# A change to a kernel

A Trainium2 kernel in Tile for eight cores. Each change is traced through the code before it is run; then its result is given, and at the end why.

## The inputs

From the reference program:

~~~python
kernel_name = 'mk_xattn_ffn_d2_seqx_r4_e7418e'
~~~

The reference program's inputs, by name, type and shape, before any split over the cores:

~~~text
x: bfloat16 [8, 512, 256]
ctx_768: bfloat16 [8, 1024, 192]
L0_xattn_w_q: bfloat16 [256, 1024]
L0_xattn_w_kv: bfloat16 [192, 2048]
L0_xattn_w_out: bfloat16 [1024, 256]
L0_xattn_b_out: bfloat16 [256]
L0_ffn_Wr: bfloat16 [256, 8]
L0_ffn_br: bfloat16 [8]
L0_ffn_W1: bfloat16 [8, 256, 256]
L0_ffn_b1: bfloat16 [8, 256]
L0_ffn_W2: bfloat16 [8, 256, 256]
L0_ffn_b2: bfloat16 [8, 256]
L1_xattn_q_w: bfloat16 [256, 256]
L1_xattn_q_b: bfloat16 [256]
L1_xattn_k_w: bfloat16 [256, 192]
L1_xattn_k_b: bfloat16 [256]
L1_xattn_v_w: bfloat16 [256, 192]
L1_xattn_v_b: bfloat16 [256]
L1_xattn_o_w: bfloat16 [256, 256]
L1_xattn_o_b: bfloat16 [256]
L1_ffn_W_in: bfloat16 [256, 1024]
L1_ffn_b_in: bfloat16 [1024]
L1_ffn_W_out: bfloat16 [1024, 256]
L1_ffn_b_out: bfloat16 [256]
~~~

## The kernel

This version passes the check below. Parts that the changes do not touch are left out, as marked.

~~~python
import concourse.bass as bass
from concourse import mybir
from concourse.masks import make_identity
F32 = mybir.dt.float32
BF = mybir.dt.bfloat16
I32 = mybir.dt.int32
U32 = mybir.dt.uint32
I16 = mybir.dt.int16
AF = mybir.ActivationFunctionType
ALU = mybir.AluOpType
AX = mybir.AxisListType.X
MAGIC = 12582912.0
GROUPS = [list(range(8))]
def input_shard_spec():
    b8 = ("core_a", "core_b", "hbm")
    return {"x": (b8, None, None), "ctx_768": (b8, None, None)}
PE = mybir.EngineType.PE
ACT = mybir.EngineType.Activation
DVE = mybir.EngineType.DVE
POOL = mybir.EngineType.Pool
def head_of(g, hh, m):
    return 8 * g + (m // 2) * 4 + hh * 2 + m % 2
# ... lines 23 to 28 stand in the diff
    def ps(self, shape, dt=F32, name="f"):
        return self.pp.tile(shape, dt, tag="f", name=name, bufs=2)
    def load(self):
        nc, cp, wp, ins = self.nc, self.cp, self.wp, self.ins
        self.ident = cp.tile([128, 128], BF, name="ident")
        make_identity(nc, self.ident[:])
        self.mhalf = cp.tile([128, 1], F32, name="mhalf")
        nc.gpsimd.memset(self.mhalf[:], -0.5)
        self.wz = cp.tile([128, 512], BF, name="wz")
        nc.vector.memset(self.wz[:], 0.0)
        z = cp.tile([128, 1], F32, name="zero1")
        nc.vector.memset(z[:], 0.0)
        z2 = wp.tile([128, 1], F32, name="zero2")
        nc.scalar.activation(z2[:], z[:], AF.Exp)
        self.c = [cp.tile([128, 4, 192], BF, name=f"c_sb{h}") for h in range(2)]
        self.c2 = [cp.tile([128, 4, 2, 64], BF, name=f"c2_{h}") for h in range(2)]
        self.x = [cp.tile([128, 2, 256], BF, name=f"x_sb{b}") for b in range(2)]
        xv = ins["x"][0].rearrange("(l t m) d -> m l t d", t=4, m=4)
        cv = ins["ctx_768"][0].rearrange("(p j) d -> p j d", j=8)
        wkv = ins["L0_xattn_w_kv"]
        wqv = ins["L0_xattn_w_q"].rearrange("(k p) f -> p k f", p=128)
        self.wq = [cp.tile([128, 2, 512], BF, name=f"wq{h}", tag=f"wq{h}") for h in range(2)]
        self.wkv0 = [[cp.tile([128, 512], BF, name=f"w{m}0{h}", tag=f"w{m}0{h}") for h in range(2)] for m in range(2)]
        self.wkv1 = [[cp.tile([128, 512], BF, name=f"w{m}1{h}", tag=f"w{m}1{h}") for h in range(2)] for m in range(2)]
        def ldkv(eng, m, h):
            cs = slice(m * 1024 + h * 512, m * 1024 + h * 512 + 512)
# ... lines 55 to 72 stand in the diff
            return t
        self.bout0 = bcast("bout0", "L0_xattn_b_out")
        self.wout = cp.tile([128, 8, 256], BF, name="wout", tag="wout")
        nc.sync.dma_start(out=self.wout[:], in_=ins["L0_xattn_w_out"].rearrange("(k p) f -> p k f", p=128))
        self.wr = cp.tile([128, 2, 8], BF, name="wr")
        nc.sync.dma_start(out=self.wr[:], in_=ins["L0_ffn_Wr"].rearrange("(k p) f -> p k f", p=128))
        self.br = cp.tile([1, 8], BF, name="br")
        nc.sync.dma_start(out=self.br[:], in_=ins["L0_ffn_br"][:].unsqueeze(0))
        self.w1nat = {}
        for nm in ("q", "v", "o"):
            n = 256 if nm in "qo" else 192
            t = cp.tile([128, 2, n], BF, name=f"l1{nm}w")
            nc.sync.dma_start(out=t[:], in_=ins[f"L1_xattn_{nm}_w"].rearrange("(k p) f -> p k f", p=128))
            self.w1nat[nm] = t
# ... lines 87 to 90 left out
        for t, key in ((self.qbp, "L1_xattn_q_b"), (self.vbp, "L1_xattn_v_b")):
            for b in range(2):
                for a in range(2):
                    src = ins[key][:].rearrange("(g a b c) -> a b c g", g=2, a=2, b=2)[a, b]
                    nc.sync.dma_start(out=t[b * 64 + a * 32:b * 64 + a * 32 + 32, :], in_=src, allow_slow_non_contiguous=True)
        self.win = cp.tile([128, 2, 1024], BF, name="win", tag="win")
        nc.sync.dma_start(out=self.win[:], in_=ins["L1_ffn_W_in"].rearrange("(k p) f -> p k f", p=128))
        self.wo2 = cp.tile([128, 8, 256], BF, name="wo2")
        nc.sync.dma_start(out=self.wo2[:], in_=ins["L1_ffn_W_out"].rearrange("(k p) f -> p k f", p=128))
        self.bin = cp.tile([128, 8], BF, name="bin")
        nc.sync.dma_start(out=self.bin[:], in_=ins["L1_ffn_b_in"][:].rearrange("(t p) -> p t", p=128), allow_slow_non_contiguous=True)
        self.bo2 = bcast("bo2", "L1_ffn_b_out")
    def constants(self):
        nc, cp, wp = self.nc, self.cp, self.wp
# ... lines 105 to 107 left out
        nc.gpsimd.memset(self.onesr[:], 0.0)
        for r in (0, 64):
            nc.gpsimd.memset(self.onesr[r:r + 1, :], 1.0)
        self.ones2 = cp.tile([128, 128], BF, name="ones2")
        nc.gpsimd.memset(self.ones2[:], 0.0)
        for r in (0, 64):
            nc.gpsimd.memset(self.ones2[r:r + 2, :], 1.0)
        self.onesf = cp.tile([1, 128], F32, name="onesf")
        nc.gpsimd.memset(self.onesf[:], 1.0)
        m8 = wp.tile([128, 8], F32, name="m8")
        nc.vector.tensor_reduce(m8[:], self.ident[:].rearrange("p (s d) -> p s d", d=16), axis=AX, op=ALU.max)
        self.mask = cp.tile([128, 4], F32, name="mask")
        nc.vector.tensor_tensor(self.mask[:], m8[:, 0:4], m8[:, 4:8], op=ALU.add)
        self.b1 = cp.tile([128, 2, 256], BF, name="b1g")
# ... lines 122 to 127 stand in the diff
        nc.gpsimd.tensor_copy(self.brf[:], self.br[:])
        self.qbf = cp.tile([128, 2], F32, name="qbf")
        self.vbf = cp.tile([128, 2], F32, name="vbf")
        nc.gpsimd.tensor_copy(self.qbf[:], self.qbp[:])
        nc.gpsimd.tensor_copy(self.vbf[:], self.vbp[:])
        self.vbq = cp.tile([128, 256], BF, name="vbq")
# ... lines 134 to 143 stand in the diff
                nc.gpsimd.tensor_tensor(self.xb[b][:, i, :], self.x[b][:, i, :], self.bout0[:], op=ALU.add)
        self.wop = cp.tile([128, 2, 2, 4, 2, 16], BF, name="wop")
        for f in range(2):
            for b in range(2):
                nc.gpsimd.tensor_copy(self.wop[:, f, b].rearrange("p m t d -> p t m d"),
                                      self.w1nat["o"][:, f, b * 128:(b + 1) * 128].rearrange("p (t m d) -> p t m d", t=2, m=4))
    def alloc(self):
        cp = self.cp
        self.xT = [cp.tile([128, 2, 256], BF, name=f"xT{b}") for b in range(2)]
        self.cT0 = cp.tile([128, 1024], BF, name="cT0")
        self.cT1 = cp.tile([128, 1024], BF, name="cT1")
        self.qT = [[cp.tile([128, 256], BF, name=f"qT{h}{b}", tag=f"qT{h}{b}") for b in range(2)] for h in range(8)]
        self.kT = [cp.tile([128, 1024], BF, name=f"kT{h}", tag=f"kT{h}") for h in range(8)]
        self.va = [[cp.tile([128, 4, 4, 65], BF, name=f"va{q}{c}", tag=f"va{q}{c}") for c in range(2)] for q in range(4)]
        for q in range(4):
# ... lines 159 to 172 stand in the diff
        self.owT = cp.tile([128, 2, 256], BF, name="owT")
        self.oT = [[cp.tile([128, 128], BF, name=f"oT{b}{g}") for g in range(4)] for b in range(2)]
        self.x2n = cp.tile([128, 4, 256], F32, name="x2n")
# ... lines 176 to 182 stand in the diff
        for i, x in enumerate(xs):
            st = wp.tile([128, 6], F32, name="ln_st")
            nc.vector.bn_stats(st[:], x)
            nc.vector.bn_aggr(mv[:, i, :], st[:])
        rs = wp.tile([128, n], F32, name="ln_rs")
# ... lines 188 to 196 stand in the diff
        for i, s in enumerate(src):
            for k in range(nk):
                for h in range(2):
                    r = slice(h * 64, h * 64 + 64)
                    nc.tensor.transpose(ps[h][:, k, i, :], s[r, k * 128:(k + 1) * 128], self.ident[r, h * 64:h * 64 + 64])
# ... lines 202 to 211 stand in the diff
            for d in range(2):
                nc.vector.tensor_copy(self.c2[h][:, :, d, :], self.c[h][:, :, 128:192])
        for e, dst in ((0, self.cT0), (1, self.cT1)):
            p = self.ps([128, 1024], BF, name="ctp")
            for j in range(8):
                src = self.c[j // 4][:, j % 4, 0:128] if e == 0 else self.c2[j // 4][:, j % 4, :, :].rearrange("p a b -> p (a b)")
                nc.tensor.transpose(p[:, j * 128:(j + 1) * 128], src, self.ident[:])
            if e == 0:
                nc.vector.tensor_copy(dst[:], p[:])
            else:
                nc.scalar.copy(dst[:], p[:])
    def warm(self, n):
        nc = self.nc
        p = self.pp.tile([128, 2, 512], F32, tag="s", name="warm", bufs=2)
        for i in range(n):
            nc.tensor.matmul(p[:, i % 2, :], self.wz[:, 0:128], self.wz[:], start=True, stop=True, skip_group_check=True)
    def mm64(self, outs, items):
        nc = self.nc
        first = True
        for i, parts in enumerate(items):
            for l, r, dup in ((p[0], p[1], p[2]) for p in parts if p[2]):
                for h, (lh, rh) in enumerate((l, r)):
                    rows = slice(h * 64, h * 64 + 64)
                    nc.tensor.matmul(outs[h][i], lh[rows], rh[rows], start=first, stop=False, skip_group_check=True)
                first = False
        begun = not first
        for i, parts in enumerate(items):
            full = [p for p in parts if not p[2]]
            for h in range(2):
                for n, p in enumerate(full):
                    nc.tensor.matmul(outs[h][i], p[h][0], p[h][1], start=not begun and i == 0 and n == 0, stop=n == len(full) - 1, skip_group_check=True)
    def l0_q(self, hp, blocks):
        nc = self.nc
        w = self.wq[hp // 4]
        cs = slice((hp % 4) * 128, (hp % 4) * 128 + 128)
        if len(blocks) == 1:
            b = blocks[0]
            p = self.ps([128, 256], name="qp")
            for k in range(2):
                nc.tensor.matmul(p[:], w[:, k, cs], self.xT[b][:, k, :], start=k == 0, stop=k == 1)
            nc.vector.tensor_copy(self.qT[hp][b][:], p[:])
            return
        ps = [self.ps([128, 256], name="qp") for _ in range(2)]
# ... lines 255 to 260 stand in the diff
        w0, w1 = self.wkv0[0][hp // 4], self.wkv1[0][hp // 4]
        sl = [slice(0, 512), slice(512, 1024)]
        ps = [self.ps([128, 512], name="kp") for _ in range(2)]
        self.mm64([[p[:]] for p in ps], [[tuple((w0[:, cs], self.cT0[:, c]) for c in sl) + (False,),
                                          tuple((w1[:, cs], self.cT1[:, c]) for c in sl) + (True,)]])
        nc.vector.tensor_copy(self.kT[hp][:, sl[0]], ps[0][:])
        if act:
            nc.scalar.copy(self.kT[hp][:, sl[1]], ps[1][:])
        else:
            nc.vector.tensor_copy(self.kT[hp][:, sl[1]], ps[1][:])
    def l0_v(self, q, c):
        nc = self.nc
        cs = slice((q % 2) * 256, (q % 2) * 256 + 256)
        w0, w1 = self.wkv0[1][q // 2], self.wkv1[1][q // 2]
        js = [[slice((4 * c + 2 * h + i) * 128, (4 * c + 2 * h + i + 1) * 128) for i in range(2)] for h in range(2)]
        ps = [self.ps([128, 2, 256], name="vp") for _ in range(2)]
        self.mm64([[p[:, i, :] for i in range(2)] for p in ps],
                  [[tuple((self.cT0[:, js[h][i]], w0[:, cs]) for h in range(2)) + (False,),
                    tuple((self.cT1[:, js[h][i]], w1[:, cs]) for h in range(2)) + (True,)] for i in range(2)])
        for h in range(2):
            nc.vector.tensor_copy(self.va[q][c][:, 2 * h:2 * h + 2, :, 0:64], ps[h][:].rearrange("p j (h d) -> p j h d", h=4))
    def scores(self, unit, k):
        nc = self.nc
        layer, pr, b = unit
        s = self.pp.tile([128, 2, 2, 256], F32, tag="s", name="sc", bufs=2)
        for jj in range(2):
            js = slice((2 * k + jj) * 128, (2 * k + jj + 1) * 128)
            for hh in range(2):
                r = slice(hh * 64, hh * 64 + 64)
                if layer == 0:
                    kk, qq = self.kT[pr][r, js], self.qT[pr][b][r, :]
                else:
                    kk, qq = self.vT[pr // 4][r, js], self.q1[pr // 4][b][r, pr % 4, :]
                nc.tensor.matmul(s[:, hh, jj, :], kk, qq, start=True, stop=True, skip_group_check=True)
        return s
    def expo(self, unit, s):
        pt = self.wp.tile([128, 2, 2, 256], BF, name="pt", bufs=5)
        self.nc.scalar.activation(pt[:], s[:], AF.Exp, scale=0.125 if unit[0] == 0 else 0.25)
        return pt
    def av(self, unit, k, pt):
        nc, wp = self.nc, self.wp
        layer, pr, b = unit
        dv = 64 if layer == 0 else 16
        if k == 0:
            self.acc = self.pp.tile([128, 2, 512], F32, tag="acc", name="acc", bufs=1)
        acc = self.acc
        w = 2 * (dv + 1)
        for hh in range(2):
            for jj in range(2):
                j = 2 * k + jj
                for t in range(2):
                    for rg in range(2):
                        r = slice(rg * 64, rg * 64 + 64)
                        if layer == 0:
                            v = self.va[pr // 2][j // 4][r, j % 4, (pr % 2) * 2 + hh, :]
                        else:
                            v = self.ka[j][r, (pr // 4) * 8 + hh * 4 + pr % 4, :]
                        o = hh * w + t * (dv + 1)
                        nc.tensor.matmul(acc[:, rg, o:o + dv + 1], pt[r, hh, jj, t * 128:(t + 1) * 128], v,
                                         start=(k == 0 and hh == 0 and jj == 0 and t == 0), stop=k == 3, skip_group_check=True)
# ... lines 321 to 335 stand in the diff
            o = self.ao1[b][h0 // 4][:, h0 % 4::2, :, :].rearrange("p h t d -> p t h d")
# ... lines 337 to 360 stand in the diff
        nc, wp = self.nc, self.wp
        p = self.ps([128, 2], name="xrp")
        for k in range(2):
            nc.tensor.matmul(p[:, k:k + 1], self.xr[0:1, k * 128:(k + 1) * 128], self.onesf[0:1, 0:1], start=True, stop=True, skip_group_check=True)
        self.xrT = wp.tile([128, 2], F32, name="xrT")
        nc.vector.tensor_copy(self.xrT[:], p[:])
    def route1(self):
        nc, wp, ins = self.nc, self.wp, self.ins
        p = self.ps([1, 8], name="rt")
        for k in range(2):
            nc.tensor.matmul(p[:], self.xrT[:, k:k + 1], self.wrf[:, k, :], start=k == 0, stop=k == 1)
        sc = wp.tile([1, 8], F32, name="rsc")
        nc.vector.tensor_tensor(sc[:], p[:], self.brf[:], op=ALU.add)
        mx = wp.tile([1, 8], F32, name="rmx")
# ... lines 375 to 389 stand in the diff
        for e in range(2):
# ... lines 391 to 397 stand in the diff
    def moe2(self, b):
        nc, wp = self.nc, self.wp
# ... lines 400 to 411 stand in the diff
        for m in range(4):
# ... lines 413 to 418 stand in the diff
        nc = self.nc
        ps = [self.ps([128, 256], name="q1p") for _ in range(2)]
        gs = [slice(g * 128, (g + 1) * 128) for g in range(2)]
        self.mm64([[p[:]] for p in ps], [[tuple((self.qwT[:, k, g], self.x3T[b][:, k, :]) for g in gs) + (False,) for k in range(2)]])
        for g in range(2):
            for m in range(4):
                nc.vector.tensor_scalar(self.q1[g][b][:, m, :], ps[g][:], self.qbf[:, g:g + 1], self.mask[:, m:m + 1], op0=ALU.add, op1=ALU.mult)
    def l1_wT(self, nm):
        nc = self.nc
        w = self.w1nat[nm]
        p = self.ps([128, 2, 256], BF, name="wtp")
        es = ((0, 0), (1, 128)) if nm == "q" else ((0, 0), (1, 64))
        for e, c0 in es:
            for f in range(2):
                nc.tensor.transpose(p[:, e, f * 128:(f + 1) * 128], w[:, f, c0:c0 + 128], self.ident[:])
        for e in range(2):
            for g in range(2):
                if nm == "q":
                    d, r = self.qwT[:, e, g * 128:(g + 1) * 128], slice(0, 128)
                elif e == 0:
# ... lines 439 to 445 left out
    def l1_vT(self, g):
# ... lines 447 to 450 left out
        self.mm64([[p[:]] for p in ps], [[tuple((self.vwT0[:, cs], self.cT0[:, c]) for c in sl) + (False,),
                                          tuple((self.vwT1[:, cs], self.cT1[:, c]) for c in sl) + (True,)]])
        for h in range(2):
            nc.vector.tensor_scalar(self.vT[g][:, sl[h]], ps[h][:], self.vbf[:, g:g + 1], None, op0=ALU.add)
    def l1_ka(self, c):
# ... lines 456 to 458 left out
        self.mm64([[p[:, i, :] for i in range(2)] for p in ps],
                  [[tuple((self.cT0[:, js[h][i]], self.vwT0[:]) for h in range(2)) + (False,),
                    tuple((self.cT1[:, js[h][i]], self.vwT1[:]) for h in range(2)) + (True,)] for i in range(2)])
        for h in range(2):
            for i in range(2):
                nc.vector.tensor_tensor(self.ka[4 * c + 2 * h + i][:, :, 0:16], ps[h][:, i, :].rearrange("p (h d) -> p h d", h=16),
                                        self.vbq[:].rearrange("p (h d) -> p h d", h=16), op=ALU.add)
    def l1_owT(self):
        nc = self.nc
        p = self.ps([128, 2, 256], BF, name="wop_p")
        for f in range(2):
            for b in range(2):
                nc.tensor.transpose(p[:, b, f * 128:(f + 1) * 128], self.wop[:, f, b].rearrange("p m t d -> p (m t d)"), self.ident[:])
        nc.vector.tensor_copy(self.owT[:], p[:])
    def winT_(self, q):
        nc = self.nc
        if q == 0:
            self.winT = [self.cp.tile([128, 4, 256], BF, name=f"winT{i}", tag=f"wq{i}") for i in range(2)]
        p = self.ps([128, 4, 256], BF, name="wip")
        for i in range(4):
            for k in range(2):
# ... lines 480 to 508 stand in the diff
        self.x3, self.xn4, self.x3b = (
            [t[:, i, :] for t in [cp.tile([128, 2, 256], F32, name=f"{nm}{h}", tag=f"{tg}{h}") for h in range(2)] for i in range(2)]
            for nm, tg in (("x3", "x1"), ("xn4", "x2"), ("x3b", "xb")))
        self.am4 = cp.tile([128, 4], F32, name="am4")
    def winq_(self, k):
        nc = self.nc
        p = self.ps([128, 1024], BF, name="wqp")
        for f in range(8):
            nc.tensor.transpose(p[:, f * 128:(f + 1) * 128], self.wqi[f // 2][:, f % 2, k * 128:(k + 1) * 128], self.ident[:])
        for h in range(2):
            nc.vector.tensor_copy(self.winq[k][h][:], p[:, h * 512:(h + 1) * 512])
    def post1a(self, b, g):
        nc = self.nc
        p = self.ps([128, 128], F32, name="o1t")
        for h in range(4):
            for m in range(4):
                r = slice(m * 32, m * 32 + 32)
                nc.tensor.matmul(p[r, h * 32:h * 32 + 32], self.ao1[b][g][r, h, :, :].rearrange("p t d -> p (t d)"), self.ident[r, m * 32:m * 32 + 32],
                                 start=True, stop=True, tile_position=(m * 32, m * 32), skip_group_check=True)
        nc.vector.tensor_copy(self.oT[b][g][:], p[:])
    def post1b(self, g):
        nc, wp = self.nc, self.wp
        p = self.ps([128, 256], name="op1")
# ... lines 532 to 540 stand in the diff
        nc.vector.tensor_reduce(m[:], am, axis=AX, op=ALU.max)
        p = self.ps([1, 128], name="gm_p")
        nc.tensor.transpose(p[:], m[:], self.identf[:])
        mine = cp.tile([1, 1], F32, name=f"gm_mine{tag}")
        nc.vector.tensor_reduce(mine[:], p[:], axis=AX, op=ALU.max)
        every = cp.tile([1, 8, 1], F32, name=f"gm_every{tag}")
        with tc.collective(replica_groups=GROUPS, shared_outs=[every[:]], sems=1) as cc:
            (recv,) = cc.sems
            inc = cc.remote_dma_broadcast_einops(every[:], mine[:], remote_sem=recv, repeat="R p f -> S p R f")
            cc.wait_inc(recv, inc, acquire=[every[:]])
        p = self.ps([128, 8], name="gm_b")
        nc.tensor.matmul(p[:], self.onesf[:], every[:, :, 0], start=True, stop=True)
        g = wp.tile([128, 1], F32, name="gm_g")
        nc.vector.tensor_reduce(g[:], p[:], axis=AX, op=ALU.max)
        nc.vector.tensor_scalar(g[:], g[:], 1e-8, None, op0=ALU.max)
        sc = cp.tile([128, 1], F32, name=f"gm_sc{tag}")
        nc.vector.reciprocal(sc[:], g[:])
        nc.vector.tensor_scalar(sc[:], sc[:], 32767.0, None, op0=ALU.mult)
        inv = cp.tile([128, 1], F32, name=f"gm_inv{tag}")
        nc.vector.tensor_scalar(inv[:], g[:], 1.0 / 32767.0, None, op0=ALU.mult)
        return sc, inv
    def ffn(self):
        nc, wp, cp, tc = self.nc, self.wp, self.cp, self.tc
        self.warm(self.W_X)
        sc, inv = self.gmax(self.am4[:], "x")
        xqT = [cp.tile([128, 2, 256], BF, name=f"xqT{b}") for b in range(2)]
        for b in range(2):
            q = []
            for i in range(2):
                xi = wp.tile([128, 256], I16, name="xi", bufs=4)
                nc.vector.tensor_scalar(xi[:], self.xn4[2 * b + i], sc[:, 0:1], None, op0=ALU.mult)
# ... lines 572 to 574 left out
            self.to_T(q, xqT[b][:], 2)
        sin = cp.tile([128, 8], F32, name="sin")
        nc.vector.tensor_scalar(sin[:], self.wamax[:, 0, :], inv[:, 0:1], None, op0=ALU.mult)
        hid = [cp.tile([128, 512], F32, name=f"hid{f}", tag=f"kT{f}") for f in range(8)]
        hm = cp.tile([128, 8], F32, name="hm")
        for fp in range(4):
            p = self.pp.tile([128, 2, 512], F32, tag="s", name="fp", bufs=2)
            for h in range(2):
# ... lines 583 to 587 left out
                nc.vector.tensor_reduce(hm[:, f:f + 1], hid[f][:], axis=AX, op=ALU.max, apply_absolute_value=True)
        self.warm(self.W_H)
        sc, inv = self.gmax(hm[:], "h")
        hb = []
        for f in range(8):
            hi = wp.tile([128, 512], I16, name="hi", bufs=4)
            if f % 3 == 2:
                nc.scalar.activation(hi[:], hid[f][:], AF.Copy, scale=sc[:, 0:1])
            else:
                nc.vector.tensor_scalar(hi[:], hid[f][:], sc[:, 0:1], None, op0=ALU.mult)
# ... lines 598 to 600 left out
            elif f in (1, 4):
                nc.scalar.copy(b[:], hi[:])
            else:
                nc.vector.tensor_copy(b[:], hi[:])
            hb.append(b)
        ot = [cp.tile([128, 256], BF, name=f"ot{t}") for t in range(4)]
        every = [cp.tile([128, 8, 256], BF, name=f"every{t}", tag=tg) for t, tg in enumerate(("evA", "evB", "wout", "win"))]
        po = [self.ps([128, 256], name=f"fo{t}") for t in range(2)] + [self.pp.tile([128, 2, 512], F32, tag="s", name="fo_s", bufs=2)[:, t, 0:256] for t in range(2)]
        po[0], po[1] = po[0][:], po[1][:]
        for f in range(8):
            for t in range(4):
                nc.tensor.matmul(po[t], hb[f][:, t * 128:(t + 1) * 128], self.wo2q[:, f, :], start=f == 0, stop=f == 7, skip_group_check=True)
        for t in range(4):
            nc.vector.scalar_tensor_tensor(ot[t][:], po[t], inv[:, 0:1], self.x3b[t], op0=ALU.mult, op1=ALU.add)
            with tc.collective(replica_groups=GROUPS, shared_outs=[every[t][:]], sems=1) as cc:
                (recv,) = cc.sems
                inc = cc.remote_dma_broadcast_einops(every[t][:], ot[t][:], remote_sem=recv, repeat="R p f -> S p R f")
# ... lines 618 to 696 stand in the diff
                pts[i] = self.expo(units[i // 4], s.pop(i))
            if 0 <= i - lag < n:
                self.av(units[(i - lag) // 4], (i - lag) % 4, pts.pop(i - lag))
            for fn, a, k in F.pop(i, []):
                fn(*a, **k)
        assert not F, F
        self.ffn()
def kernel(tc, ins, outs):
    with tc.sbuf_pool(name="cp", bufs=1) as cp, tc.sbuf_pool(name="wp", bufs=2) as wp, tc.psum_pool(name="pp", bufs=1) as pp:
        Net(tc, ins, outs, cp, wp, pp).run()
~~~

## The check

Each version is built for the chip and then run in the instruction-level simulator with its race detector on. The run must end, and the outputs must be finite and agree with the reference within bounds. A version can fail by a data race, a semaphore race, a deadlock, NaN or inf, wrong values, a read of memory that it has not written, or a refusal by the build. The simulator fills memory that was never written with NaN and refuses most reads of bytes that still belong to an earlier tile. Tile gives a tile its slot at its first write; tiles of one tag take their slots in the order in which the code first writes them, while other ready work may be reordered; a deadlock over slots is found when the kernel is built.

## Change 1, to the kernel above

~~~diff
--- before.py
+++ after.py
@@ -23,6 +23,8 @@
 class Net:
     W_X = 16
     W_H = 14
+    NB = 3
+    LEAD = {1: (3, 5), 2: (7, 8, 10, 12), 3: (14, 15), 4: (17, 19, 21, 23), 5: (25, 26), 6: (27, 28, 30, 32), 7: (34, 35)}
     def __init__(self, tc, ins, outs, cp, wp, pp):
         self.tc, self.nc, self.ins, self.out = tc, tc.nc, ins, outs[0]
         self.cp, self.wp, self.pp = cp, wp, pp
@@ -55,18 +57,18 @@
             eng.dma_start(out=self.wkv0[m][h][:], in_=wkv[0:128, cs])
             for o in (0, 64):
                 eng.dma_start(out=self.wkv1[m][h][o:o + 64, :], in_=wkv[128:192, cs])
-        for m in range(4):
-            nc.scalar.dma_start(out=self.x[0][m * 32:m * 32 + 32, :, :], in_=xv[m][:, 0:2, :])
         for h in range(2):
             nc.sync.dma_start(out=self.c[h][:], in_=cv[:, h * 4:h * 4 + 4, :])
+        for m in range(4):
+            (nc.gpsimd if m < 2 else nc.scalar).dma_start(out=self.x[0][m * 32:m * 32 + 32, :, :], in_=xv[m][:, 0:2, :])
+        ldkv(nc.sync, 0, 0)
         nc.scalar.dma_start(out=self.wq[0][:], in_=wqv[:, :, 0:512])
-        ldkv(nc.sync, 0, 0)
+        ldkv(nc.sync, 1, 0)
         for m in range(4):
-            nc.scalar.dma_start(out=self.x[1][m * 32:m * 32 + 32, :, :], in_=xv[m][:, 2:4, :])
-        ldkv(nc.scalar, 1, 0)
+            nc.gpsimd.dma_start(out=self.x[1][m * 32:m * 32 + 32, :, :], in_=xv[m][:, 2:4, :])
         ldkv(nc.sync, 0, 1)
+        nc.sync.dma_start(out=self.wq[1][:], in_=wqv[:, :, 512:1024])
         ldkv(nc.sync, 1, 1)
-        nc.sync.dma_start(out=self.wq[1][:], in_=wqv[:, :, 512:1024])
         def bcast(name, key):
             t = cp.tile([128, 256], BF, name=name)
             nc.sync.dma_start(out=t[:], in_=ins[key][:].partition_broadcast(128))
@@ -122,6 +124,12 @@
         self.b2 = cp.tile([128, 256], BF, name="b2g")
         nc.gpsimd.memset(self.b1[:], 0.0)
         nc.gpsimd.memset(self.b2[:], 0.0)
+        self.ao1 = [[cp.tile([128, 4, 2, 16], BF, name=f"ao1_{b}{g}") for g in range(4)] for b in range(2)]
+        self.ka = [cp.tile([128, 16, 17], BF, name=f"ka{j}") for j in range(8)]
+        for j in range(8):
+            nc.gpsimd.memset(self.ka[j][:, :, 16:17], 1.0)
+    def constants1(self):
+        nc, cp = self.nc, self.cp
         self.wrf = cp.tile([128, 2, 8], F32, name="wrf")
         nc.gpsimd.tensor_copy(self.wrf[:], self.wr[:])
         self.brf = cp.tile([1, 8], F32, name="brf")
@@ -134,10 +142,6 @@
         for g in range(2):
             nc.gpsimd.tensor_copy(self.vbq[:, g * 128:(g + 1) * 128].rearrange("p (b a c) -> p b a c", b=2, a=2),
                                   self.vb[:, g * 128:(g + 1) * 128].rearrange("p (a b c) -> p b a c", b=2, a=2))
-        self.ao1 = [[cp.tile([128, 4, 2, 16], BF, name=f"ao1_{b}{g}") for g in range(4)] for b in range(2)]
-        self.ka = [cp.tile([128, 16, 17], BF, name=f"ka{j}") for j in range(8)]
-        for j in range(8):
-            nc.gpsimd.memset(self.ka[j][:, :, 16:17], 1.0)
         self.xb = [cp.tile([128, 2, 256], F32, name=f"xb{b}", tag=f"xb{b}") for b in range(2)]
         for b in range(2):
             for i in range(2):
@@ -159,14 +163,14 @@
             for c in range(2):
                 self.nc.gpsimd.memset(self.va[q][c][:, :, :, 64:65], 1.0)
         self.den = cp.tile([128, 2, 8, 2, 4], F32, name="den")
-        self.ao = [cp.tile([128, 2, 1024], BF, name=f"ao{b}") for b in range(2)]
+        self.ao = [[cp.tile([128, 2, 512], BF, name=f"ao{b}{h}") for h in range(2)] for b in range(2)]
         self.x1 = [cp.tile([128, 2, 256], F32, name=f"x1{b}", tag=f"x1{b}") for b in range(2)]
         self.x2 = [cp.tile([128, 2, 256], F32, name=f"x2{b}", tag=f"x2{b}") for b in range(2)]
         self.x2b = [cp.tile([128, 2, 256], F32, name=f"x2b{b}") for b in range(2)]
         self.x2T = [cp.tile([128, 2, 256], BF, name=f"x2T{b}") for b in range(2)]
         self.x3T = [cp.tile([128, 2, 256], BF, name=f"x3T{b}") for b in range(2)]
-        self.W1 = cp.tile([128, 2, 2, 256], BF, name="W1g")
-        self.W2 = cp.tile([128, 2, 2, 256], BF, name="W2g")
+        self.W1 = [cp.tile([128, 2, 256], BF, name=f"W1g{e}") for e in range(2)]
+        self.W2 = [cp.tile([128, 2, 256], BF, name=f"W2g{e}") for e in range(2)]
         self.qwT = cp.tile([128, 2, 256], BF, name="qwT")
         self.vwT0 = cp.tile([128, 256], BF, name="vwT0")
         self.vwT1 = cp.tile([128, 256], BF, name="vwT1")
@@ -176,7 +180,7 @@
         self.x2d = self.tc.dram_tile([512, 256], F32, name="x2d")
         self.vT = [cp.tile([128, 1024], BF, name=f"vT{g}") for g in range(2)]
         self.q1 = [[cp.tile([128, 4, 256], BF, name=f"q1_{g}{b}") for b in range(2)] for g in range(2)]
-    def layernorm(self, xs, outs_):
+    def ln_stats(self, xs):
         nc, wp = self.nc, self.wp
         n = len(xs)
         mv = wp.tile([128, n, 2], F32, name="ln_mv")
@@ -188,9 +192,10 @@
         ve = wp.tile([128, n], F32, name="ln_ve")
         nc.gpsimd.tensor_scalar(ve[:], mv[:, :, 1], 1e-5, None, op0=ALU.add)
         nc.gpsimd.tensor_tensor(rs[:], ve[:], self.mhalf[:].to_broadcast([128, n]), op=ALU.pow)
+        return mv, rs
+    def ln_norm(self, xs, outs_, st):
         for i, (x, o) in enumerate(zip(xs, outs_)):
-            nc.vector.tensor_scalar(o, x, mv[:, i, 0:1], rs[:, i:i + 1], op0=ALU.subtract, op1=ALU.mult)
-        return mv, rs
+            self.nc.vector.tensor_scalar(o, x, st[0][:, i, 0:1], st[1][:, i:i + 1], op0=ALU.subtract, op1=ALU.mult)
     def to_T(self, src, dst, nk):
         nc = self.nc
         ps = [self.ps([128, nk, 2, 64], BF, name="trp") for _ in range(2)]
@@ -202,10 +207,15 @@
         dv = dst.rearrange("p k (i h c) -> p k i h c", i=2, h=2)
         for h in range(2):
             nc.vector.tensor_copy(dv[:, :, :, h, :], ps[h][:])
-    def ln_x(self, b):
-        xn = self.wp.tile([128, 2, 256], BF, name="xn")
-        self.layernorm([self.x[b][:, i, :] for i in range(2)], [xn[:, i, :] for i in range(2)])
-        self.to_T([xn[:, i, :] for i in range(2)], self.xT[b][:], 2)
+    def ln_x(self, b, step):
+        xs = [self.x[b][:, i, :] for i in range(2)]
+        if step == 0:
+            self.lx = self.ln_stats(xs)
+        elif step == 1:
+            self.xn_x = self.wp.tile([128, 2, 256], BF, name="xn")
+            self.ln_norm(xs, [self.xn_x[:, i, :] for i in range(2)], self.lx)
+        else:
+            self.to_T([self.xn_x[:, i, :] for i in range(2)], self.xT[b][:], 2)
     def ctx_T(self):
         nc = self.nc
         for h in range(2):
@@ -255,6 +265,8 @@
         self.mm64([[p[:]] for p in ps], [[((w[:, k, cs], self.xT[0][:, k, :]), (w[:, k, cs], self.xT[1][:, k, :]), False) for k in range(2)]])
         for b in range(2):
             nc.vector.tensor_copy(self.qT[hp][b][:], ps[b][:])
+    def l0_qB(self):
+        self.l0_q(0, [1])
     def l0_k(self, hp, act=False):
         nc = self.nc
         cs = slice((hp % 4) * 128, (hp % 4) * 128 + 128)
@@ -321,15 +333,14 @@
         if k < 3:
             return
         a = wp.tile([128, 2 * w], F32, name=f"accs{layer}")
-        with self.tc.high_priority():
-            nc.vector.tensor_copy(a[:], acc[:, 0, 0:2 * w])
-            nc.vector.tensor_tensor(a[:], a[:], acc[:, 1, 0:2 * w], op=ALU.add)
+        nc.vector.tensor_copy(a[:], acc[:, 0, 0:2 * w])
+        nc.vector.tensor_tensor(a[:], a[:], acc[:, 1, 0:2 * w], op=ALU.add)
         av = a[:].rearrange("p (h t d) -> p t h d", h=2, t=2)
         nc.vector.tensor_copy(self.den[:, layer, pr, :, 2 * b:2 * b + 2], av[:, :, :, dv].rearrange("p t h -> p h t"))
         rc = wp.tile([128, 2, 2, 1], F32, name="rc")
         nc.vector.reciprocal(rc[:], av[:, :, :, dv:dv + 1])
         if layer == 0:
-            o = self.ao[b][:, :, pr * 128:(pr + 1) * 128].rearrange("p t (h d) -> p t h d", h=2)
+            o = self.ao[b][pr // 4][:, :, (pr % 4) * 128:(pr % 4) * 128 + 128].rearrange("p t (h d) -> p t h d", h=2)
         else:
             g, m = pr // 4, pr % 4
             h0 = head_of(g, 0, m)
@@ -337,24 +348,28 @@
         nc.vector.tensor_tensor(o, av[:, :, :, 0:dv], rc[:].to_broadcast([128, 2, 2, dv]), op=ALU.mult)
     def post0a(self, b, half):
         if half == 0:
-            self.aT = self.wp.tile([128, 8, 256], BF, name="aT", bufs=1)
-        self.to_T([self.ao[b][:, i, half * 512:(half + 1) * 512] for i in range(2)], self.aT[:, half * 4:(half + 1) * 4, :], 4)
+            self.aT = [self.wp.tile([128, 4, 256], BF, name=f"aT{h}", bufs=1) for h in range(2)]
+        self.to_T([self.ao[b][half][:, i, :] for i in range(2)], self.aT[half][:], 4)
     def post0b(self, b, part):
         nc, wp = self.nc, self.wp
         if part == 0:
             self.op = [self.ps([128, 256], name="op") for _ in range(2)]
         for i in range(2):
             for k in range(4 * part, 4 * part + 4):
-                nc.tensor.matmul(self.op[i][:], self.aT[:, k, i * 128:(i + 1) * 128], self.wout[:, k, :], start=k == 0, stop=k == 7)
+                nc.tensor.matmul(self.op[i][:], self.aT[part][:, k % 4, i * 128:(i + 1) * 128], self.wout[:, k, :], start=k == 0, stop=k == 7)
         if part == 0:
             return
         for i in range(2):
             nc.vector.tensor_tensor(self.x1[b][:, i, :], self.op[i][:], self.xb[b][:, i, :], op=ALU.add)
-        self.xn0 = wp.tile([128, 2, 256], BF, name="xn")
-        mv, rs = self.layernorm([self.x1[b][:, i, :] for i in range(2)], [self.xn0[:, i, :] for i in range(2)])
+        self.ln0 = self.ln_stats([self.x1[b][:, i, :] for i in range(2)])
+    def post0n(self, b):
+        nc, wp = self.nc, self.wp
+        mv, rs = self.ln0
         if b == 0:
             self.xr = wp.tile([1, 256], F32, name="xr")
             nc.vector.tensor_scalar(self.xr[:], self.x1[0][0:1, 0, :], mv[0:1, 0, 0:1], rs[0:1, 0:1], op0=ALU.subtract, op1=ALU.mult)
+        self.xn0 = wp.tile([128, 2, 256], BF, name="xn")
+        self.ln_norm([self.x1[b][:, i, :] for i in range(2)], [self.xn0[:, i, :] for i in range(2)], self.ln0)
     def post0c(self, b):
         self.to_T([self.xn0[:, i, :] for i in range(2)], self.x2T[b][:], 2)
     def route0(self):
@@ -375,15 +390,14 @@
         nc.vector.max(mx[:], sc[:])
         ix = wp.tile([1, 8], U32, name="rix")
         nc.vector.max_index(ix[:], mx[:], sc[:])
-        for e in range(2):
-            r = nc.sync.value_load(ix[0:1, e:e + 1], min_val=0, max_val=7)
-            ds = bass.ds(r, 1)
-            nc.sync.dma_start(out=self.W1[:, e, :, :], in_=ins["L0_ffn_W1"][ds].rearrange("o (k p) f -> p (o k) f", p=128))
+        for e, eng in enumerate((nc.sync, nc.gpsimd)):
+            ds = bass.ds(eng.value_load(ix[0:1, e:e + 1], min_val=0, max_val=7), 1)
+            eng.dma_start(out=self.W1[e][:], in_=ins["L0_ffn_W1"][ds].rearrange("o (k p) f -> p (o k) f", p=128))
             for h in (0, 64):
-                nc.sync.dma_start(out=self.b1[h:h + 1, e, :], in_=ins["L0_ffn_b1"][ds])
-            nc.sync.dma_start(out=self.W2[:, e, :, :], in_=ins["L0_ffn_W2"][ds].rearrange("o (k p) f -> p (o k) f", p=128))
+                eng.dma_start(out=self.b1[h:h + 1, e, :], in_=ins["L0_ffn_b1"][ds])
+            eng.dma_start(out=self.W2[e][:], in_=ins["L0_ffn_W2"][ds].rearrange("o (k p) f -> p (o k) f", p=128))
             for h in (0, 64):
-                nc.sync.dma_start(out=self.b2[h + e:h + e + 1, :], in_=ins["L0_ffn_b2"][ds])
+                eng.dma_start(out=self.b2[h + e:h + e + 1, :], in_=ins["L0_ffn_b2"][ds])
     def moe1(self, b):
         nc, wp = self.nc, self.wp
         self.hT = wp.tile([128, 4, 256], BF, name="moeh")
@@ -391,7 +405,7 @@
             ps = [self.ps([128, 256], name="mh") for _ in range(2)]
             fs = [slice(f * 128, (f + 1) * 128) for f in range(2)]
             self.mm64([[p[:]] for p in ps],
-                      [[tuple((self.W1[:, e, k, f], self.x2T[b][:, k, :]) for f in fs) + (False,) for k in range(2)]
+                      [[tuple((self.W1[e][:, k, f], self.x2T[b][:, k, :]) for f in fs) + (False,) for k in range(2)]
                        + [tuple((self.b1[:, e, f], self.onesr[:]) for f in fs) + (True,)]])
             for f in range(2):
                 nc.scalar.activation(self.hT[:, 2 * e + f, :], ps[f][:], AF.Gelu)
@@ -400,12 +414,11 @@
         ps = [self.ps([128, 256], name="mo") for _ in range(2)]
         ts = [slice(i * 128, (i + 1) * 128) for i in range(2)]
         self.mm64([[p[:]] for p in ps],
-                  [[tuple((self.hT[:, ef, t], self.W2[:, ef // 2, ef % 2, :]) for t in ts) + (False,) for ef in range(4)]
+                  [[tuple((self.hT[:, ef, t], self.W2[ef // 2][:, ef % 2, :]) for t in ts) + (False,) for ef in range(4)]
                    + [((self.ones2[:], self.b2[:]),) * 2 + (True,)]])
         for i in range(2):
             nc.vector.scalar_tensor_tensor(self.x2[b][:, i, :], ps[i][:], 0.5, self.x1[b][:, i, :], op0=ALU.mult, op1=ALU.add)
-        self.xn1 = wp.tile([128, 2, 256], BF, name="xn")
-        self.layernorm([self.x2[b][:, i, :] for i in range(2)], [self.xn1[:, i, :] for i in range(2)])
+        self.ln1 = self.ln_stats([self.x2[b][:, i, :] for i in range(2)])
         for i in range(2):
             nc.gpsimd.tensor_tensor(self.x2b[b][:, i, :], self.x2[b][:, i, :], self.ob[:], op=ALU.add)
         dv = self.x2d[:, :].rearrange("(l t m) d -> m l t d", t=4, m=4)
@@ -413,6 +426,9 @@
             nc.sync.dma_start(out=dv[m][:, 2 * b:2 * b + 2, :], in_=self.x2b[b][m * 32:m * 32 + 32, :, :])
         if b == 1:
             nc.sync.dma_start(out=self.x2n[:], in_=self.x2d[:, :].rearrange("(g p) d -> p g d", p=128))
+    def pre1n(self, b):
+        self.xn1 = self.wp.tile([128, 2, 256], BF, name="xn")
+        self.ln_norm([self.x2[b][:, i, :] for i in range(2)], [self.xn1[:, i, :] for i in range(2)], self.ln1)
     def pre1a(self, b):
         self.to_T([self.xn1[:, i, :] for i in range(2)], self.x3T[b][:], 2)
     def pre1b(self, b):
@@ -480,29 +496,33 @@
                 f = q * 4 + i
                 nc.tensor.transpose(p[:, i, k * 128:(k + 1) * 128], self.win[:, k, f * 128:(f + 1) * 128], self.ident[:])
         nc.vector.tensor_copy(self.winT[q][:], p[:])
-    def wquant(self):
+    def wq_scale(self, m):
         nc, cp, wp = self.nc, self.cp, self.wp
-        self.wamax = cp.tile([128, 2, 8], F32, name="wamax")
-        sc = cp.tile([128, 2, 8], F32, name="wsc")
-        self.wqi = [cp.tile([128, 2, 256], BF, name=f"wqi{i}", tag=f"w{i // 2}0{i % 2}") for i in range(4)]
-        self.wo2q = cp.tile([128, 8, 256], BF, name="wo2q")
-        for m in range(2):
-            am = self.wamax[:, m, :]
-            for h in range(2):
-                src = self.winT[h][:] if m == 0 else self.wo2[:, h * 4:h * 4 + 4, :]
-                nc.vector.tensor_reduce(am[:, h * 4:h * 4 + 4], src, axis=AX, op=ALU.max, apply_absolute_value=True)
-            nc.vector.tensor_scalar(am, am, 1e-8, None, op0=ALU.max)
-            nc.vector.reciprocal(sc[:, m, :], am)
-            nc.vector.tensor_scalar(sc[:, m, :], sc[:, m, :], 127.0, None, op0=ALU.mult)
-            nc.vector.tensor_scalar(am, am, 1.0 / 127.0, None, op0=ALU.mult)
-            for f in range(8):
-                src = self.winT[f // 4][:, f % 4, :] if m == 0 else self.wo2[:, f, :]
-                t = wp.tile([128, 256], I16, name="wqt")
-                nc.vector.tensor_scalar(t[:], src, sc[:, m, f:f + 1], 127.0, op0=ALU.mult, op1=ALU.min)
-                if m == 0:
-                    nc.vector.tensor_scalar(self.wqi[f // 2][:, f % 2, :], t[:], -128.0, None, op0=ALU.max)
-                else:
-                    nc.vector.tensor_scalar(self.wo2q[:, f, :], t[:], -128.0, am[:, f:f + 1], op0=ALU.max, op1=ALU.mult)
+        if m == 0:
+            self.wamax = cp.tile([128, 2, 8], F32, name="wamax")
+            self.wsc = cp.tile([128, 2, 8], F32, name="wsc")
+            self.wqi = [cp.tile([128, 2, 256], BF, name=f"wqi{i}", tag=f"w{i // 2}0{i % 2}") for i in range(4)]
+            self.wo2q = cp.tile([128, 8, 256], BF, name="wo2q")
+        am, sc = self.wamax[:, m, :], self.wsc[:, m, :]
+        for h in range(2):
+            src = self.winT[h][:] if m == 0 else self.wo2[:, h * 4:h * 4 + 4, :]
+            nc.vector.tensor_reduce(am[:, h * 4:h * 4 + 4], src, axis=AX, op=ALU.max, apply_absolute_value=True)
+        nc.vector.tensor_scalar(am, am, 1e-8, None, op0=ALU.max)
+        nc.vector.reciprocal(sc, am)
+        nc.vector.tensor_scalar(sc, sc, 127.0, None, op0=ALU.mult)
+        nc.vector.tensor_scalar(am, am, 1.0 / 127.0, None, op0=ALU.mult)
+    def wq_round(self, m, fs):
+        nc, wp = self.nc, self.wp
+        for f in fs:
+            src = self.winT[f // 4][:, f % 4, :] if m == 0 else self.wo2[:, f, :]
+            t = wp.tile([128, 256], I16, name="wqt")
+            nc.vector.tensor_scalar(t[:], src, self.wsc[:, m, f:f + 1], 127.0, op0=ALU.mult, op1=ALU.min)
+            if m == 0:
+                nc.vector.tensor_scalar(self.wqi[f // 2][:, f % 2, :], t[:], -128.0, None, op0=ALU.max)
+            else:
+                nc.vector.tensor_scalar(self.wo2q[:, f, :], t[:], -128.0, self.wamax[:, m, f:f + 1], op0=ALU.max, op1=ALU.mult)
+    def ffn_alloc(self):
+        nc, cp = self.nc, self.cp
         self.winq = [[cp.tile([128, 512], BF, name=f"winq{k}{h}", tag=f"w{k}1{h}") for h in range(2)] for k in range(2)]
         self.binf = cp.tile([128, 8], F32, name="binf")
         nc.gpsimd.tensor_copy(self.binf[:], self.bin[:])
@@ -532,9 +552,12 @@
         for b in range(2):
             nc.tensor.matmul(p[:], self.oT[b][g][:], self.owT[:, b, :], start=b == 0, stop=b == 1)
         nc.vector.tensor_tensor(self.x3[g], p[:], self.x2n[:, g, :], op=ALU.add)
-        self.layernorm([self.x3[g]], [self.xn4[g]])
+        self.ln4 = self.ln_stats([self.x3[g]])
+        nc.gpsimd.tensor_tensor(self.x3b[g], self.x3[g], self.bo2[:], op=ALU.add)
+    def post1c(self, g):
+        nc = self.nc
+        self.ln_norm([self.x3[g]], [self.xn4[g]], self.ln4)
         nc.vector.tensor_reduce(self.am4[:, g:g + 1], self.xn4[g], axis=AX, op=ALU.max, apply_absolute_value=True)
-        nc.gpsimd.tensor_tensor(self.x3b[g], self.x3[g], self.bo2[:], op=ALU.add)
     def gmax(self, am, tag):
         nc, wp, cp, tc = self.nc, self.wp, self.cp, self.tc
         m = wp.tile([128, 1], F32, name="gm_m")
@@ -618,79 +641,90 @@
                 cc.wait_inc(recv, inc, acquire=[every[t][:]])
             nc.sync.dma_start(out=self.out[:, t * 128:(t + 1) * 128, :].rearrange("r p d -> p r d"), in_=every[t][:])
     def run(self):
-        A, B = 0, 1
         with self.tc.manual_schedule(engines={PE, ACT, DVE, POOL}):
             self.load()
             self.alloc()
-            self.warm(10)
+            self.warm(8)
+            self.ln_x(0, 0)
             self.ctx_T()
-            self.ln_x(0)
+            self.ln_x(0, 1)
             self.l0_k(0, act=True)
-            self.l0_q(0, [A])
-            self.ln_x(1)
+            self.ln_x(0, 2)
+            self.l0_q(0, [0])
+            self.ln_x(1, 0)
             self.constants()
-        with self.tc.manual_schedule(engines={PE, ACT, POOL}):
             self.main()
     def main(self):
         A, B = 0, 1
-        units = []
-        for hp in range(2):
-            units += [(0, hp, A), (0, hp, B)]
-        units += [(0, hp, A) for hp in range(2, 8)] + [(0, hp, B) for hp in range(2, 8)]
+        NB = self.NB
+        units = [(0, hp, b) for hp in range(NB) for b in (A, B)]
+        units += [(0, hp, A) for hp in range(NB, 8)] + [(0, hp, B) for hp in range(NB, 8)]
         units += [(1, p, A) for p in range(8)] + [(1, p, B) for p in range(8)]
         n = 4 * len(units)
         F = {}
         def at(slot, fn, *a, **k):
             F.setdefault(slot, []).append((fn, a, k))
         at(0, self.l0_v, 0, 0)
-        at(1, self.l0_q, 0, [B])
+        at(1, self.ln_x, 1, 1)
         at(1, self.l0_v, 0, 1)
-        first = {hp: min(4 * i for i, u in enumerate(units) if u[:2] == (0, hp)) for hp in range(8)}
-        q = []
+        at(2, self.ln_x, 1, 2)
+        at(2, self.l0_qB)
         for hp in range(1, 8):
+            f = min(4 * i for i, u in enumerate(units) if u[:2] == (0, hp))
+            d = self.LEAD[hp]
+            at(d[0], self.l0_k, hp)
+            at(d[1], self.l0_q, hp, [A, B])
+            assert max(d[0], d[1]) < f - 1, (hp, f)
             if hp % 2 == 0:
-                q += [(self.l0_k, hp), (self.l0_q, hp, [A, B]), (self.l0_v, hp // 2, 0), (self.l0_v, hp // 2, 1)]
-            else:
-                q += [(self.l0_k, hp), (self.l0_q, hp, [A, B])]
-        slots = [3, 4] + [6, 8, 10, 12] + [13, 14] + [16, 17, 19, 20] + [22, 23] + [25, 26, 28, 29] + [31, 32]
-        for s, it in zip(slots, q):
-            at(s, *it)
-        at(32, self.l1_wT, "q")
-        at(33, self.l1_wT, "v")
-        at(34, self.l1_owT)
+                at(d[2], self.l0_v, hp // 2, 0)
+                at(d[3], self.l0_v, hp // 2, 1)
+                assert max(d[2], d[3]) < f + 1, (hp, f)
+        at(12, self.constants1)
         a0 = max(4 * i for i, u in enumerate(units) if u[0] == 0 and u[2] == A) + 4
         b0 = max(4 * i for i, u in enumerate(units) if u[0] == 0 and u[2] == B) + 4
+        at(a0 - 8, self.l1_wT, "q")
+        at(a0 - 7, self.l1_wT, "v")
+        at(a0 - 6, self.l1_owT)
+        at(a0 - 3, self.l1_vT, 0)
+        at(a0 + 1, self.l1_ka, 0)
+        at(a0 + 2, self.l1_ka, 1)
+        at(a0 + 10, self.l1_vT, 1)
         for z, b in ((a0, A), (b0, B)):
-            at(z + 2, self.post0a, b, 0)
+            at(z - 4, self.post0a, b, 0)
+            at(z + 4, self.post0b, b, 0)
             at(z + 3, self.post0a, b, 1)
-            at(z + 5, self.post0b, b, 0)
-            at(z + 6, self.post0b, b, 1)
+            at(z + 5, self.post0b, b, 1)
+            at(z + 7, self.post0n, b)
             if b == A:
-                at(z + 9, self.route0)
-                at(z + 10, self.route1)
-            at(z + 10, self.post0c, b)
-            at(z + 16 if b == A else z + 12, self.moe1, b)
-            at(z + 18 if b == A else z + 14, self.moe2, b)
-            at(z + 21 if b == A else z + 18, self.pre1a, b)
-            at(z + 22 if b == A else z + 20, self.pre1b, b)
-        at(a0 + 11, self.l1_vT, 0)
-        at(a0 + 12, self.l1_ka, 0)
-        at(a0 + 13, self.l1_ka, 1)
-        at(a0 + 14, self.l1_vT, 1)
-        at(b0 + 6, self.winT_, 0)
-        at(b0 + 8, self.winT_, 1)
-        at(b0 + 8, self.wquant)
-        at(b0 + 33, self.winq_, 0)
-        at(b0 + 35, self.winq_, 1)
+                at(z + 8, self.route0)
+                at(z + 9, self.route1)
+            at(z + 9, self.post0c, b)
+            y = z + 13 if b == A else z + 11
+            at(y, self.moe1, b)
+            at(y + 2, self.moe2, b)
+            at(y + 4, self.pre1n, b)
+            at(y + 5, self.pre1a, b)
+            at(y + 6, self.pre1b, b)
+        at(b0 + 18, self.winT_, 0)
+        at(b0 + 19, self.winT_, 1)
+        for i in range(2):
+            at(b0 + 20 + i, self.wq_scale, i)
+        for i in range(8):
+            at(b0 + 22 + i, self.wq_round, 0, [i])
+            at(b0 + 22 + i, self.wq_round, 1, [i])
+        at(b0 + 31, self.ffn_alloc)
+        at(b0 + 32, self.winq_, 0)
+        at(b0 + 34, self.winq_, 1)
         for g in range(4):
             at(b0 + 8 * (g + 1) + 3, self.post1a, A, g)
             z = b0 + 32 + 8 * (g + 1)
             at(z + 2, self.post1a, B, g)
             at(z + 3, self.post1b, g)
+            at(z + 5, self.post1c, g)
         s = {0: self.scores(units[0], 0)}
         pts = {}
         lag = 1
-        for i in range(n + 12):
+        for i in range(n + 8):
             if i + 1 < n:
                 s[i + 1] = self.scores(units[(i + 1) // 4], (i + 1) % 4)
             if i < n:
~~~

### Trace

1. Hunks in order.
   - Class constants `NB = 3` and the `LEAD` slot table.
   - Load queues: x, c, wq and wkv move among sync, scalar and gpsimd.
   - `constants` is split, and `constants1` carries `wrf`, `brf`, `vbq`, `xb`, `wop`; `ao1` and `ka` stay in the early part.
   - `ao`, `W1`, `W2`, `aT` become lists of smaller tiles.
   - `layernorm` becomes `ln_stats` plus `ln_norm`; new `post0n`, `pre1n`, `post1c`; `ln_x` gets steps.
   - `high_priority` is removed in `av`.
   - Expert loads are split over sync and gpsimd.
   - `wquant` becomes `wq_scale`, `wq_round`, `ffn_alloc`.
   - `run`/`main`: DVE joins the manual schedule for the main part, most slots are recomputed, and the loop end is `n + 8`.

2. The unit list by hand. With `NB = 3`, `[(0, hp, b) for hp in range(NB) for b in (A, B)]` gives units 0 to 5. Then hp 3..7 for A gives units 6 to 10, and hp 3..7 for B gives 11 to 15. Layer 1 A is 16 to 23 and layer 1 B is 24 to 31. So n = 128. `a0` = 4·10 + 4 = 44 and `b0` = 4·15 + 4 = 64.

3. Do the `LEAD` asserts hold? First slots f are 8, 16, 24, 28, 32, 36, 40 for hp 1..7. The k/q maxima are 5, 8, 15, 19, 26, 28, 35, each below f − 1 (7, 15, 23, 27, 31, 35, 39). The v maxima are 12, 23, 32 against f + 1 = 17, 29, 37. All hold.

4. Start of the stream. Scores for unit 0 need `qT[0][0]` and `kT[0]`, both written in `run`. `l0_v(0,0)` is at slot 0 and `av` for k = 0 comes at i = 1. `l0_v(0,1)` is at slot 1, before k = 2 at i = 3. `l0_qB` at slot 2 follows `ln_x(1, 2)` in that slot's list; unit 1's scores are emitted at i = 3. Order holds.

5. `constants1` at slot 12: the first printed readers are `l1_owT` at 38 (`wop`), `l1_vT(0)` at 41 (`vbf`), `l1_ka` at 45 (`vbq`) and `post0b` at 49 (`xb`). All come later. The `ka` ones columns and `ao1` tiles come from `constants`.

6. Tag "f" has two slots. `post0b(b, 0)` takes both for `self.op` and keeps them until `post0b(b, 1)`. With PE in written order, any "f" user between them would be stuck. For A these are slots 48 and 49; for B, 68 and 69. Near them are `l1_ka` at 45/46, `post0a` at 47/67, `route0` at 52, `route1` at 53, `post0c` at 53/73 and `l1_vT(1)` at 54; `post1a(A, 0)` is at 75. Nothing falls between, so this closes.

7. `ao` halves: half 0 holds hp 0..3. A's hp 3 is unit 6, whose last `av` is at i = 28, and `post0a(A, 0)` is at 40. Half 1's last unit is 10, with its last `av` at i = 44, and `post0a(A, 1)` is at 47. For B, hp 3 is unit 11 with last `av` at 48, `post0a(B, 0)` at 60; unit 15 ends at 64, `post0a(B, 1)` at 67. `aT` with `bufs=1`: A's last read is at 49, B's first write at 60. Fine.

8. Held statistics: `ln0` lives 49 to 51 and 69 to 71, `ln1` lives 59 to 61 and 77 to 79, `ln4` for two slots each. No other `ln_stats` call falls inside these windows, so the ring of two is enough. `xr` is written at 51 and read by `route0` at 52.

9. Layer 1 chain for A. `y = z + 13` gives 57: `moe1` 57, `moe2` 59, `pre1n` 61, `pre1a` 62, `pre1b` at y + 6 = 63. `pre1b` is the writer of `self.q1[g][b][:, m, :]`. Is 63 early enough for unit 16, (1, 0, A)?

10. The loop body at i = 63 opens with `s[i + 1] = self.scores(units[(i + 1) // 4], (i + 1) % 4)`, that is `scores(units[16], 0)`. The layer 1 branch takes `self.q1[pr // 4][b][r, pr % 4, :]`, here `self.q1[0][0]`, as the matmul's moving operand. Next come `expo` and `av`, and only then `for fn, a, k in F.pop(i, [])`, which holds `pre1b(A)`. So the first read of `q1[0][A]` is written before its only printed write. No assert covers layer 1.

11. Could another line have filled `q1` earlier? `alloc` ends with the `cp.tile` call for `q1`, with no memset after it, and `q1` is named elsewhere only in `scores`. Its tag has a single tile. Before the change, `a0` was 40 (the last A unit of layer 0 had index 9), `pre1b(A)` stood at 62, and unit 16's first scores at i = 63: one slot to spare. Now `a0` moved by 4 and the chain was shortened by only 3, so the margin is gone. Tile derives dependencies from accesses in written order, so the read gets no wait on a later write; PE order is manual as well.

12. The B side: `pre1b(B)` is at 64 + 11 + 6 = 81, and unit 24's first scores are emitted at i = 95. That is early enough. `vT[0]` at 41 precedes 63, and `vT[1]` at 54 precedes unit 20.

13. Remaining places, briefly. `winT_` at 82/83 reuses the `wq` tags, last read at 35. `wq_round` at 86 to 93 follows the scales at 84/85 and reuses `w.0.` tags whose `l0_k`/`l0_v` readers end by 35. `ffn_alloc` at 95 precedes `winq_` at 96 and `post1b` at 107; the `x1`, `x2`, `xb` readers end by 79. `post1c` reaches 133, inside `range(136)`, so `assert not F` holds. Expert loads write separate `W1[e]`, `W2[e]`, and the shared `b1`, `b2` rows go to distinct bytes.

14. Weighing: the only fault found is the first layer 1 scores matmul for A, which reads `q1[0][0]` one call before `pre1b(A)` writes it. It is certain on every schedule, since it is fixed in the traced order. Those bytes have never been written, so the forecast is a refused or NaN read of unwritten memory, met before any wrong output.

Verdict before the run: it reads memory that it has not written, or goes out of bounds (chance of passing: 4 in 100).

### Result

The version read memory that it had not written, or went out of bounds.

~~~text
concourse.bass_interp.WorkerFailure: Worker process crashed during simulation: 1 (exit code 1), 2 (exit code 1), 3 (exit code 1), 4 (exit code 1), 5 (exit code 1), 6 (exit code 1), 7 (exit code 1), 8 (exit code 1)
Worker 1 raised RuntimeError: Attempt to read data for sbuf tensor q1_00_275 (id: 112) accessed memory that's uninitialized
(The other workers' errors are in this exception's `raised`, and on stderr.)
~~~

## Trying a fix

Steps 9 to 11 found it. q1_00 is `self.q1[0][0]`; worker 1 reports its unwritten read, at slot 63's `scores(units[16], 0)`, before `pre1b(A)`. Making `y` 56 puts `pre1b(A)` at 62 and keeps all chain gaps. The B writer, at 81, already precedes 95.

~~~diff
--- before.py
+++ after.py
@@ -700,5 +700,5 @@
                 at(z + 9, self.route1)
             at(z + 9, self.post0c, b)
-            y = z + 13 if b == A else z + 11
+            y = z + 12 if b == A else z + 11
             at(y, self.moe1, b)
             at(y + 2, self.moe2, b)
~~~

For A, `moe1`, `moe2`, `pre1n`, `pre1a` and `pre1b` now stand at 56, 58, 60, 61 and 62, so both of A's `q1` tiles are written before slot 63 reads `q1[0][0]`. `moe1` still follows `route1` at 53 and `l1_vT(1)` at 54. `post0a(B, 0)` shares slot 60 with `pre1n(A)` but holds no conflicting tile. The remaining risk is a fault that the early crash hid, such as in the split expert loads or the later quantisation. Chance of passing: 86 in 100.

The patched version passed the check.

The run confirms that moving A's five calls one slot earlier closes the fault; the patched version was not run on a chip. The patch cures the order itself. "Keeps all chain gaps" holds only from `moe1` on: the gap from `route1` and `post0c` at 53 shrinks from four slots to three. Shortening only the step to `pre1b`, to `y + 5` for A, would also place it at 62.

## Why change 1 failed

The rule comes from the message and the code: a plain matmul may read an SBUF tensor only after an instruction that writes the bytes it reads has run, so in Tile that writer has to be traced before the matmul. Before the change, `a0` = 40 and the A offset 22 put the writer in slot 62, the last one whose list runs before body 63 opens with the read.

A chip would be harmed (not run): nothing makes a read wait for a write traced after it, so the k = 0 scores of unit 16 would use bytes that are not the queries.

The trace in hindsight. The forecast was right, and by the real cause: step 10, on the slot computed in step 9.

Step 11 is false in "one slot to spare". The old slot, 40 + 22 = 62, was the last legal one, since the read opens body 63; nothing was spare. Its shift of 4 − 3 = 1 is right and is the whole fault. Step 14's "one call before" is false as well: `expo` and `av` are called between the read and `pre1b(A)`, as step 10 says. Step 1 is false in naming `c` and `wq` among the loads that move to another queue: `c` and `wq[1]` stay on sync and `wq[0]` on scalar, so only `x` and `wkv` change queue. The fault does not turn on this.

The message confirms that no line left out fills `q1[0][0]` first. The patched version's pass shows no further fault in the simulator, with A's calls from `moe1` to `pre1b` one slot earlier; it does not test the reasons of steps 3 to 8, 12 and 13 one by one.

To carry over. When a hand-written slot schedule is moved, recompute each producer's slot against the first consumer's, and note whether the loop body runs the consumer before or after the slot's list; here both fell in body 63 with the reader first, and the asserts covered only layer 0.
